# A change to a kernel

A Trainium2 kernel in Tile. Each change is traced through the code before it is run; then its result is given, and at the end why.

## The inputs

From the reference program:

~~~python
kernel_name = 'mk_xattn_seq_d4_seqx_r4_b4bd35'
~~~

The reference program's inputs, by name, type and shape:

~~~text
x: float32 [4, 512, 512]
ctx_2048: float32 [4, 512, 512]
mask_Bx1xSxS2_ff0: float32 [4, 1, 512, 512]
mask_BxS2_ik0: int32 [4, 512]
L0_xattn_Wq: float32 [512, 512]
L0_xattn_bq: float32 [512]
L0_xattn_Wk: float32 [512, 128]
L0_xattn_bk: float32 [128]
L0_xattn_Wv: float32 [512, 128]
L0_xattn_bv: float32 [128]
L0_xattn_Wo: float32 [512, 512]
L0_xattn_bo: float32 [512]
L0_xattn_gamma: float32 [512]
L0_xattn_beta: float32 [512]
L1_xattn_ln1_w: float32 [512]
L1_xattn_ln1_b: float32 [512]
L1_xattn_ln2_w: float32 [512]
L1_xattn_ln2_b: float32 [512]
L1_xattn_maa_x: float32 [512]
L1_xattn_maa_w: float32 [512]
L1_xattn_maa_k: float32 [512]
L1_xattn_maa_v: float32 [512]
L1_xattn_maa_r: float32 [512]
L1_xattn_maa_g: float32 [512]
L1_xattn_maa_w1: float32 [512, 160]
L1_xattn_maa_w2: float32 [5, 32, 512]
L1_xattn_time_decay: float32 [512]
L1_xattn_decay_w1: float32 [512, 64]
L1_xattn_decay_w2: float32 [64, 512]
L1_xattn_faaaa: float32 [32, 16, 1]
L1_xattn_Wr: float32 [512, 512]
L1_xattn_Wk: float32 [512, 512]
L1_xattn_Wv: float32 [512, 512]
L1_xattn_Wg: float32 [512, 512]
L1_xattn_Wo: float32 [512, 512]
L1_xattn_gn_w: float32 [512]
L1_xattn_gn_b: float32 [512]
L1_xattn_fmaa_k: float32 [512]
L1_xattn_fmaa_r: float32 [512]
L1_xattn_fWk: float32 [512, 512]
L1_xattn_fWr: float32 [512, 512]
L1_xattn_fWv: float32 [512, 512]
L2_xattn_ln1_w: float32 [512]
L2_xattn_ln1_b: float32 [512]
L2_xattn_ln2_w: float32 [512]
L2_xattn_ln2_b: float32 [512]
L2_xattn_maa_x: float32 [512]
L2_xattn_maa_w1: float32 [512, 160]
L2_xattn_maa_w2: float32 [5, 32, 512]
L2_xattn_maa_stack: float32 [5, 512]
L2_xattn_time_decay: float32 [512]
L2_xattn_decay_w1: float32 [512, 64]
L2_xattn_decay_w2: float32 [64, 512]
L2_xattn_faaaa: float32 [32, 16]
L2_xattn_Wr: float32 [512, 512]
L2_xattn_Wk: float32 [512, 512]
L2_xattn_Wv: float32 [512, 512]
L2_xattn_Wg: float32 [512, 512]
L2_xattn_Wo: float32 [512, 512]
L2_xattn_gn_w: float32 [512]
L2_xattn_gn_b: float32 [512]
L2_xattn_ffn_maa_k: float32 [512]
L2_xattn_ffn_maa_r: float32 [512]
L2_xattn_ffn_Wk: float32 [512, 512]
L2_xattn_ffn_Wr: float32 [512, 512]
L2_xattn_ffn_Wv: float32 [512, 512]
L3_xattn_q_w: float32 [512, 512]
L3_xattn_q_b: float32 [512]
L3_xattn_kv_w: float32 [512, 1024]
L3_xattn_kv_b: float32 [1024]
L3_xattn_out_w: float32 [512, 512]
L3_xattn_out_b: float32 [512]
L3_xattn_postnorm_w: float32 [512]
L3_xattn_mlp_w1: float32 [512, 2048]
L3_xattn_mlp_b1: float32 [2048]
L3_xattn_mlp_w2: float32 [2048, 512]
L3_xattn_mlp_b2: float32 [512]
~~~

## The kernel

This version passes the check below. Parts that the changes do not touch are left out, as marked.

~~~python
from contextlib import ExitStack
import concourse.bass as bass
import concourse.tile as tile
from concourse import mybir
from concourse._compat import with_exitstack
from concourse.masks import make_identity
F32 = mybir.dt.float32
I32 = mybir.dt.int32
AF = mybir.ActivationFunctionType
ALU = mybir.AluOpType
AX = mybir.AxisListType
PSUM = bass.MemoryType.PSUM
P = 128
B, L, C = 4, 512, 512
KC = C // P
LT = L // P
HS = 16
TS = 256
BUFS = {"mix": 4, "cx": 3}
NW = 4
NVEC = 15
(V_MAAX, V_MAA, V_DECAY, V_LN1W, V_LN1B, V_GNW, V_GNB, V_LN2W, V_LN2B, V_FK, V_FR) = (
# ... lines 23 to 25 left out
def tile_xattn_rwkv_perceiver(ctx: ExitStack, tc: tile.TileContext, t: dict, out: bass.AP):
    nc = tc.nc
    const = ctx.enter_context(tc.tile_pool(name="const", bufs=1))
    xpool = ctx.enter_context(tc.tile_pool(name="xres", bufs=1))
    wpool = ctx.enter_context(tc.tile_pool(name="w", bufs=NW))
    ident = const.tile([P, P], F32, name="ident")
    make_identity(nc, ident)
    mhalf = const.tile([P, TS // 4], F32, name="mhalf")
    nc.gpsimd.memset(mhalf, -0.5)
    def group_mask(n, name):
        g = P // n
        m = const.tile([P, n], F32, name=name)
        nc.gpsimd.memset(m, 1.0)
        nc.gpsimd.affine_select(
            out=m, in_=m, compare_op=ALU.is_ge, fill=0.0, base=0, pattern=[[-g, n]], channel_multiplier=1
        )
        nc.gpsimd.affine_select(
            out=m, in_=m, compare_op=ALU.is_ge, fill=0.0, base=g - 1, pattern=[[g, n]], channel_multiplier=-1
        )
        return m
    mask16 = group_mask(8, "mask16")
    xn = [[xpool.tile([P, C], F32, name=f"x_{b}_{lt}") for lt in range(LT)] for b in range(B)]
    def load_w(src, name):
        w = wpool.tile([P, KC, C], F32, tag="w", name=name)
        nc.sync.dma_start(w, src.rearrange("(k p) n -> p k n", p=P))
        return w
    def row_bcast(pool, src, n, name):
        r = pool.tile([P, n], F32, name=name)
        nc.sync.dma_start(r, src[None, :].to_broadcast([P, n]))
        return r
    def mm(ps, pairs):
        for i, (lhsT, rhs) in enumerate(pairs):
            nc.tensor.matmul(ps, lhsT, rhs, start=(i == 0), stop=(i == len(pairs) - 1))
    def inv_sqrt(pool, var, n, scale, eps, tag):
        r = pool.tile([P, n], F32, tag=tag, name=tag)
        nc.vector.tensor_scalar(r, var, scale, eps, ALU.mult, ALU.add)
        nc.gpsimd.tensor_tensor(r, r, mhalf[:, :n], ALU.pow)
        return r
    def layer_norm(pool, tiles, eps, dst):
        n = len(tiles)
        mv = pool.tile([P, n, 2], F32, tag="ln_mv", name="ln_mv")
        for i, x in enumerate(tiles):
            st = pool.tile([P, 6], F32, tag="ln_st", name="ln_st", bufs=2)
            nc.vector.bn_stats(st, x)
            nc.vector.bn_aggr(mv[:, i, :], st)
        rstd = inv_sqrt(pool, mv[:, :, 1], n, 1.0, eps, "ln_rs")
        for i, x in enumerate(tiles):
            nc.vector.tensor_scalar(dst[i], x, mv[:, i, 0:1], rstd[:, i : i + 1], ALU.subtract, ALU.mult)
    def layer0():
        NG, NKV, HD = 4, 8, 16
        NR = 4
        with (
            tc.tile_pool(name="l0c", bufs=1) as cp,
            tc.tile_pool(name="l0b", bufs=2) as bp,
            tc.tile_pool(name="l0s", bufs=2) as sp,
            tc.tile_pool(name="l0ps", bufs=6, space=PSUM) as ps_s,
            tc.tile_pool(name="l0pt", bufs=1, space=PSUM) as ps_t,
            tc.tile_pool(name="l0po", bufs=1, space=PSUM) as ps_o,
        ):
            wk = cp.tile([P, KC, P], F32, name="wk")
            nc.sync.dma_start(wk, t["L0_Wk"].rearrange("(k p) n -> p k n", p=P))
            bk = cp.tile([P, 1], F32, name="bk")
            nc.sync.dma_start(bk, t["L0_bk"][:, None])
            bq = cp.tile([P, NG], F32, name="bq")
            nc.sync.dma_start(bq, t["L0_bq"])
            wq = wv = wo = bv = bo = gamma = beta = None
            par = mask16.rearrange("p (r a) -> p a r", a=2)
            pm2 = cp.tile([P, 2], F32, name="pm2")
            nc.vector.tensor_reduce(pm2, par, AX.X, ALU.add)
            bkm = cp.tile([P, 2], F32, name="bkm")
            nc.vector.tensor_scalar(bkm, pm2, bk, None, ALU.mult)
            one2 = cp.tile([P, 2], F32, name="one2")
            first = ident.rearrange("p (r a c) -> p a r c", a=2, c=HD)[:, :, :, 0]
            nc.vector.tensor_reduce(one2, first, AX.X, ALU.add)
            for a in range(2):
                nc.vector.tensor_tensor(bkm[:, a : a + 1], bkm[:, a : a + 1], one2[:, 1 - a : 2 - a], ALU.add)
            nc.vector.tensor_scalar(bq, bq, 0.25, None, ALU.mult)
            mxs = cp.tile([P, 2, LT, P], F32, name="mxs")
            nc.gpsimd.memset(mxs, 0.0)
            st = {}
            def loads(b):
                nonlocal wq, wv, bv
                d = st[b] = {"q": [None] * NG, "nm": [None] * LT, "nmT": [None] * LT, "o2": None}
                cT = d["cT"] = bp.tile([P, KC, L], F32, tag="cT", name="cT", bufs=1)
                nc.sync.dma_start(cT, t["ctxT"][:, b * L : (b + 1) * L].rearrange("(k p) n -> p k n", p=P))
                yield
                if wq is None:
                    wq = load_w(t["L0_Wq"], "l0_wq")
                xT = d["xT"] = bp.tile([P, KC, L], F32, tag="xT", name="xT", bufs=1)
                nc.sync.dma_start(xT, t["xT"][:, b * L : (b + 1) * L].rearrange("(k p) n -> p k n", p=P))
                if wv is None:
                    wv = cp.tile([P, KC, P], F32, name="wv")
                    nc.sync.dma_start(wv, t["L0_Wv"].rearrange("(k p) n -> p k n", p=P))
                    bv = row_bcast(cp, t["L0_bv"], P, "bv")
                yield
            def mask(b, lt):
                nm = st[b]["nm"][lt] = bp.tile([P, L], F32, tag="nm", name="nm", bufs=5)
                nc.sync.dma_start(nm, t["mask0"][b, 0, lt * P : (lt + 1) * P, :])
            def residual(b):
                nonlocal wo, bo, gamma, beta
                if wo is None:
                    wo = load_w(t["L0_Wo"], "l0_wo")
                    bo = row_bcast(cp, t["L0_bo"], C, "bo")
                    gamma = row_bcast(cp, t["L0_gamma"], C, "gamma")
                    beta = row_bcast(cp, t["L0_beta"], C, "beta")
                for lt in range(LT):
                    nc.sync.dma_start(xn[b][lt], t["x"][b, lt * P : (lt + 1) * P, :])
            def keys(b):
                d = st[b]
                km = d["km"] = bp.tile([P, 2, L], F32, tag="km", name="km")
                pk = ps_s.tile([P, L], F32, tag="s", name="pk")
                mm(pk, [(wk[:, k, :], d["cT"][:, k, :]) for k in range(KC)])
                for a in range(2):
                    nc.scalar.activation(
                        km[:, a, :], pk, AF.Identity, bias=bkm[:, a : a + 1], scale=pm2[:, a : a + 1]
                    )
            def vals(b):
                d = st[b]
                vp = d["vp"] = bp.tile([P, LT, NKV, 2 * HD], F32, tag="vp", name="vp")
                nc.gpsimd.memset(vp, 0.0)
                nc.gpsimd.memset(vp[:, :, :, HD : HD + 1], 1.0)
                pv = ps_s.tile([P, LT, NKV, HD], F32, tag="s", name="pv")
                for s in range(LT):
                    mm(
                        pv[:, s].rearrange("p h d -> p (h d)"),
                        [(d["cT"][:, k, s * P : (s + 1) * P], wv[:, k, :]) for k in range(KC)],
                    )
                for s in range(LT):
                    nc.vector.tensor_tensor(
                        vp[:, s, :, :HD], pv[:, s], bv.rearrange("p (h d) -> p h d", d=HD), ALU.add
                    )
            def query(b, g):
                d = st[b]
                q = d["q"][g] = bp.tile([P, L], F32, tag="q", name="q", bufs=3)
                pq = ps_s.tile([P, L], F32, tag="s", name="pq")
                mm(pq, [(wq[:, k, g * P : (g + 1) * P], d["xT"][:, k, :]) for k in range(KC)])
                nc.scalar.activation(q, pq, AF.Identity, bias=bq[:, g : g + 1], scale=0.25)
            def maskT(b, s):
                d = st[b]
                pt = ps_s.tile([P, L], F32, tag="s", name="ptm")
                for lt in range(LT):
                    nc.tensor.transpose(pt[:, lt * P : (lt + 1) * P], d["nm"][lt][:, s * P : (s + 1) * P], ident)
                nmT = d["nmT"][s] = bp.tile([P, L], F32, tag="nmT", name="nmT", bufs=5)
                nc.scalar.copy(nmT, pt)
            def scores(u):
                b, g, a, lt = u
                d = st[b]
                ps = []
                for r in range(NR):
                    rs = slice(32 * r, 32 * r + 32)
                    psc = ps_s.tile([P, L], F32, tag="s", name="psc")
                    nc.tensor.matmul(
                        psc,
                        d["q"][g][rs, lt * P : (lt + 1) * P],
                        d["km"][rs, a, :],
                        start=True,
                        stop=True,
                        tile_position=(32 * r, 0),
                    )
                    ps.append(psc)
                for r in range(NR):
                    sc = sp.tile([P, L], F32, tag="sc", name="sc", bufs=2)
                    c = 32 * r + HD * (1 - a)
                    nc.vector.tensor_tensor_reduce(
                        sc, ps[r], d["nm"][lt], 1.0, -3.0e38, ALU.add, ALU.max, mxs[:, a, lt, c : c + 1]
                    )
            def lowered(u):
                b, g, a, _ = u
                d = st[b]
                pt = ps_t.tile([P, LT, P], F32, tag="t", name="pmx")
                for lt in range(LT):
                    nc.tensor.transpose(pt[:, lt, :], mxs[:, a, lt, :], ident)
                q2 = d["q2"] = sp.tile([P, L], F32, tag="q2", name="q2")
                nc.vector.tensor_tensor(q2, d["q"][g], pt.rearrange("p l q -> p (l q)"), ALU.subtract)
            def turned(u, s, aT):
                b, g, a, _ = u
                d = st[b]
                w = sp.tile([P, NR, L], F32, tag="aT", name="aT", bufs=5)
                aT.append(w)
                nmT = d["nmT"][s]
                n = 1
                for r in range(NR):
                    rs = slice(32 * r, 32 * r + 32)
                    pst = ps_s.tile([P, L], F32, tag="s", name="pst")
                    nc.tensor.matmul(
                        pst,
                        d["km"][rs, a, s * P : (s + 1) * P],
                        d["q2"][rs, :],
                        start=True,
                        stop=True,
                        tile_position=(32 * r, 0),
                    )
                    if r < n:
                        nc.vector.tensor_tensor(w[:, r, :], pst, nmT, ALU.add)
                    else:
                        nc.scalar.copy(w[:, r, :], pst)
                nc.gpsimd.tensor_tensor(
                    w[:, n:, :], w[:, n:, :], nmT[:, None, :].to_broadcast([P, NR - n, L]), ALU.add
                )
            def weights(s, aT):
                w = aT[s].rearrange("p r l -> p (r l)")
                nc.scalar.activation(w, w, AF.Exp)
            def values(u, aT, po, ss):
                b, g, a, _ = u
                for s in ss:
                    for r in range(NR):
                        nc.tensor.matmul(
                            po[32 * r : 32 * r + 32, :],
                            st[b]["vp"][:, s, 2 * r + a, :],
                            aT[s][:, r, :],
                            start=(s == 0),
                            stop=(s == LT - 1),
                            tile_position=(0, 32 * r),
                        )
            def outputs(u, po):
                b, g, a, _ = u
                d = st[b]
                o1 = sp.tile([P, L], F32, tag="o1", name="o1")
                nc.scalar.copy(o1, po)
                yield
                if d["o2"] is None:
                    d["o2"] = [
                        sp.tile([P, NR, 2, NG, HD], F32, tag="o2", name="o2", bufs=2 * LT) for _ in range(LT)
                    ]
                pn = ps_t.tile([P, LT, NR, 2 * HD], F32, tag="t", name="pn")
                for lt in range(LT):
                    nc.tensor.transpose(
                        pn[:, lt].rearrange("p r d -> p (r d)"), o1[:, lt * P : (lt + 1) * P], ident
                    )
                rs = sp.tile([P, LT, NR], F32, tag="rs", name="rs")
                nc.vector.reciprocal(rs, pn[:, :, :, HD])
                for lt in range(LT):
                    nc.vector.tensor_tensor(
                        d["o2"][lt][:, :, a, g, :],
                        pn[:, lt, :, :HD],
                        rs[:, lt, :, None].to_broadcast([P, NR, HD]),
                        ALU.mult,
                    )
            def finish(b, lt):
                o2 = st[b]["o2"][lt].rearrange("p r a g d -> p (r a g d)")
                pt = ps_t.tile([P, KC, P], F32, tag="t", name="pt2")
                for k in range(KC):
                    nc.tensor.transpose(pt[:, k, :], o2[:, k * P : (k + 1) * P], ident)
                y = sp.tile([P, KC, P], F32, tag="o1", name="o3")
                nc.scalar.copy(y, pt)
                yield
                pp = ps_s.tile([P, C], F32, tag="s", name="pp")
                mm(pp, [(y[:, k, :], wo[:, k, :]) for k in range(KC)])
                x = xn[b][lt]
                nc.gpsimd.tensor_tensor(x, x, bo, ALU.add)
                nc.vector.tensor_tensor(x, pp, x, ALU.add)
                yield
                layer_norm(sp, [x], 1e-6, [x])
                nc.gpsimd.tensor_tensor(x, x, gamma, ALU.mult)
                nc.gpsimd.tensor_tensor(x, x, beta, ALU.add)
            units = [(b, g, a, lt) for b in range(B) for g in range(NG) for a in range(2) for lt in range(LT)]
            NU = len(units) // B
            todo = {}
            def later(i, f, *args):
                todo.setdefault(i, []).append(lambda: f(*args))
            def values_of(u, aT, ss, box):
                if ss[0] == 0:
                    box.append(ps_o.tile([P, L], F32, tag="o", name="po"))
                values(u, aT, box[0], ss)
            def spread(i, gen):
                if next(gen, NU) is None:
                    later(i + 1, spread, i + 1, gen)
            for b in range(B):
                o = b * NU
                ld = loads(b)
                if b == 0:
                    for _ in ld:
                        pass
                    for lt in range(LT):
                        mask(b, lt)
                    keys(b)
                    query(b, 0)
                    vals(b)
                    for s in range(LT):
                        maskT(b, s)
                    later(0, residual, b)
                else:
                    later(o - 29, next, ld)
                    later(o - 10, next, ld)
                    later(o - 8, keys, b)
                    later(o - 6, vals, b)
                    later(o - 3, query, b, 0)
                    for s in range(LT):
                        later(o - 3 + s, mask, b, s)
                    for s in range(LT):
                        later(o + 2 + s, maskT, b, s)
                    later(o + 2, residual, b)
                for g in range(1, NG):
                    later(o + NG * 2 * g - 4, query, b, g)
                for lt in range(LT):
                    n = o + NU + 8 + 2 * lt + lt // 2
                    later(n, lambda n=n, b=b, lt=lt: spread(n, finish(b, lt)))
            for i in range(len(units) + 21):
                if i < len(units):
                    u = units[i]
                    scores(u)
                    if u[3] == LT - 1:
                        aT, box = [], []
                        later(i + 1, lowered, u)
                        for s in range(LT):
                            later(i + 2 + s, turned, u, s, aT)
                        for s in range(LT):
                            later(i + 3 + s, weights, s, aT)
                        later(i + 6, values_of, u, aT, (0, 1), box)
                        later(i + 7, values_of, u, aT, (2, 3), box)
                        later(i + 7, lambda i=i, u=u, box=box: spread(i + 7, outputs(u, box[0])))
                for f in todo.pop(i, []):
                    f()
    def recurrent():
        E = mybir.EngineType
        with tc.manual_schedule(engines={E.PE, E.DVE, E.Activation, E.Pool}):
            recurrent_layers()
    def recurrent_layers():
        NI = 4
        NT = TS // P
        units = [(li, b, hf) for li in (1, 2) for b in range(B) for hf in range(L // TS)]
        orders = {1: "wkvrg", 2: "kwvrg"}
        G = 2 * NI
        EARLY, SOON, MID, LATE = range(4)
        with (
            tc.tile_pool(name="rl", bufs=1) as lp,
            tc.tile_pool(name="rm", bufs=2) as mp,
            tc.tile_pool(name="rs", bufs=2) as sp,
            tc.tile_pool(name="rpv", bufs=1, space=PSUM) as pvr,
            tc.tile_pool(name="rpy", bufs=1, space=PSUM) as pyp,
            tc.tile_pool(name="rpp", bufs=3, space=PSUM) as pp,
        ):
            k32 = group_mask(32, "k32")
            ksel = lp.tile([P, 4, 32], F32, name="ksel")
            nc.vector.tensor_copy(ksel, k32[:, None, :].to_broadcast([P, 4, 32]))
            kself = ksel.rearrange("p a h -> p (a h)")
            g32 = lp.tile([P, 32], F32, name="g32")
            nc.vector.tensor_reduce(g32, ident.rearrange("p (a h) -> p h a", a=4), AX.X, ALU.add)
            gm32 = lp.tile([P, 32], F32, name="gm32")
            nc.vector.tensor_scalar(gm32, g32, 1.0 / HS, None, ALU.mult)
            vsel = lp.tile([P, 32, 4], F32, name="vsel")
            nc.vector.tensor_copy(vsel, g32[:, :, None].to_broadcast([P, 32, 4]))
            vself = vsel.rearrange("p h a -> p (h a)")
            gsel = lp.tile([P, 4, 32], F32, name="gsel")
            nc.vector.tensor_copy(gsel, g32[:, None, :].to_broadcast([P, 4, 32]))
            gself = gsel.rearrange("p a h -> p (a h)")
            gmean = lp.tile([P, P], F32, name="gmean")
            nc.vector.tensor_scalar(gmean, gself, 1.0 / HS, None, ALU.mult)
            W = [lp.tile([P, 8, TS + 1], F32, name=f"W{i}") for i in range(2)]
            for w_ in W:
                nc.gpsimd.memset(w_[:, :, 0:1], 0.0)
            rp = lp.tile([P, TS], F32, name="rp")
            nc.gpsimd.memset(rp, 0.0)
            stT = lp.tile([P, KC, B, 2], F32, name="stT")
            nc.sync.dma_start(stT, t["stT"].rearrange("(k p) b r -> p k b r", p=P))
            small = {}
            def load_small(li):
                n = f"L{li}_"
                d = small[li] = {}
                vec = d["vec"] = lp.tile([P, KC, NVEC], F32, tag="vec", name=n + "vec", bufs=2)
                nc.sync.dma_start(vec, t[n + "vec"].rearrange("(k p) v -> p k v", p=P))
                vk = d["vk"] = lp.tile([P, NI, NVEC], F32, tag="veck", name=n + "veck", bufs=2)
                nc.sync.dma_start(vk, t[n + "vec"].rearrange("(p i) v -> p i v", i=NI))
                u = d["u"] = lp.tile([P, NI], F32, tag="u", name=n + "u", bufs=2)
                nc.sync.dma_start(u, t[n + "u"].rearrange("h (a i) -> (h a) i", i=NI))
                vp = lp.tile([P, NI, NVEC], F32, tag="vecp", name=n + "vecp", bufs=1)
# ... lines 392 to 395 left out
                gn = d["gn"] = lp.tile([P, NI, 2], F32, tag="gnv", name=n + "gn", bufs=2)
                nc.vector.tensor_scalar(gn, vp[:, :, V_GNW : V_GNB + 1], 0.5, None, ALU.mult)
                w1 = d["w1"] = lp.tile([P, KC, 160], F32, tag="w1", name=n + "w1")
                nc.sync.dma_start(w1, t[n + "maa_w1"].rearrange("(k p) n -> p k n", p=P))
                w2 = d["w2"] = lp.tile([P, C], F32, tag="w2", name=n + "w2")
                nc.sync.dma_start(w2, t[n + "maa_w2"][0:4].rearrange("f d c -> (f d) c"))
                dw1 = d["dw1"] = lp.tile([P, KC, 64], F32, tag="dw1", name=n + "dw1")
                nc.sync.dma_start(dw1, t[n + "decay_w1"].rearrange("(k p) n -> p k n", p=P))
                dw2 = d["dw2"] = lp.tile([96, C], F32, tag="dw2", name=n + "dw2")
                nc.sync.dma_start(dw2[:64, :], t[n + "decay_w2"])
                nc.sync.dma_start(dw2[64:, :], t[n + "maa_w2"][4])
            def perm(w, i):
                return w.rearrange("p (m i) -> p i m", i=NI)[:, i]
            def flat(a):
                return a.rearrange("p a l -> p (a l)")
            def stats(tag, tiles):
                mv = sp.tile([P, NT, 2], F32, tag="mv_" + tag, name="ln_mv")
                for i, x in enumerate(tiles):
                    s6 = sp.tile([P, 6], F32, tag="ln_st", name="ln_st", bufs=4)
                    nc.vector.bn_stats(s6, x)
                    nc.vector.bn_aggr(mv[:, i, :], s6)
                nm = mv[:, :, 0]
                nc.vector.tensor_scalar(nm, nm, -1.0, None, ALU.mult)
                rstd = inv_sqrt(sp, mv[:, :, 1], NT, 1.0, 1e-5, "rs_" + tag)
                nc.gpsimd.tensor_tensor(nm, nm, rstd, ALU.mult)
                return nm, rstd
            def scaled(tag, tiles, nm, rstd):
                z = mp.tile([P, NT, C], F32, tag=tag, name="z", bufs=BUFS[tag])
                for i, x in enumerate(tiles):
                    nc.scalar.activation(
                        z[:, i], x, AF.Identity, bias=nm[:, i : i + 1], scale=rstd[:, i : i + 1]
                    )
                return z
            def turned(z, vec, xa, wi, bi):
                for k in range(0, KC, 2):
                    pt = pp.tile([P, 2, NT, P], F32, tag="p", name="ptn")
                    for a in range(2):
                        for i in range(NT):
                            nc.tensor.transpose(pt[:, a, i, :], z[:, i, (k + a) * P : (k + a + 1) * P], ident)
                    for a in range(2):
                        nc.scalar.activation(
                            xa[:, k + a, 1:],
                            pt[:, a].rearrange("p i l -> p (i l)"),
                            AF.Identity,
                            bias=vec[:, k + a, bi : bi + 1],
                            scale=vec[:, k + a, wi : wi + 1],
                        )
            st = {}
            def mixes(q):
                li, b, hf = units[q]
                n = f"L{li}_"
                if li not in small:
# ... lines 448 to 452 left out
                xa = mp.tile([P, KC, TS + 1], F32, tag="xa", name="xa", bufs=1)
                tiles = xn[b][hf * NT : (hf + 1) * NT]
                nm, rstd = stats("mix", tiles)
                yield -10, EARLY
                z = scaled("mix", tiles, nm, rstd)
                yield -9, EARLY
                turned(z, vec, xa, V_LN1W, V_LN1B)
                nc.scalar.copy(xa[:, :, 0], stT[:, :, b, 1] if hf == 0 else st[q - 1]["last"])
                last = d["last"] = sp.tile([P, KC], F32, tag="last", name="last")
# ... lines 462 to 464 left out
                sx = mp.tile([P, KC, TS], F32, tag="sx", name="sx", bufs=1)
                nc.gpsimd.tensor_tensor(sx, xa[:, :, :TS], cur, ALU.subtract)
                yield -9, LATE
                mix = mp.tile([P, KC, TS], F32, tag="mix", name="mixx", bufs=BUFS["mix"])
                for k in range(KC):
                    nc.vector.scalar_tensor_tensor(
                        mix[:, k], sx[:, k], vec[:, k, V_MAAX : V_MAAX + 1], cur[:, k], ALU.mult, ALU.add
                    )
                yield -8, EARLY
                th = sp.tile([P, 2, TS], F32, tag="th", name="th", bufs=1)
                pm = pp.tile([P, TS], F32, tag="p", name="pm")
                mm(pm, [(c["w1"][:, k, :P], mix[:, k, :]) for k in range(KC)])
                nc.scalar.activation(th[:, 0, :], pm, AF.Tanh)
                pm = pp.tile([P, TS], F32, tag="p", name="pm")
# ... lines 479 to 489 left out
                def second(pair):
                    for x in pair:
                        ms[x] = mp.tile([P, KC, TS], F32, tag="mix", name="mix_" + x, bufs=BUFS["mix"])
                    for k in range(0, KC, 2):
                        pms = {x: pp.tile([P, 2, TS], F32, tag="p", name="pmm") for x in pair}
# ... lines 495 to 512 left out
                def mixed(pair):
                    for x in pair:
                        nc.vector.tensor_tensor(ms[x], ms[x], sx, ALU.mult)
                        nc.gpsimd.tensor_tensor(ms[x], ms[x], cur, ALU.add)
                def product(x):
                    dst = d[x] = mp.tile(full, F32, tag="o_" + x, name="o_" + x)
                    wx = load_w(t[n + "W" + x], n + "w" + x)
                    for i in range(0, NI, 2):
                        pm = pp.tile([P, 2, TS], F32, tag="p", name="pm")
# ... lines 522 to 535 left out
                        if x == "g":
                            nc.scalar.activation(dst[:, i : i + 2, :], pm, AF.Tanh, scale=0.5)
                            gates.append((flat(dst[:, i : i + 2, :]), flat(pm)))
                            continue
                        nc.scalar.copy(dst[:, i : i + 2, :], pm)
# ... lines 541 to 553 left out
                pm = pp.tile([P, TS], F32, tag="p", name="pm")
                mm(pm[:64], [(c["dw1"][:, k], ms["w"][:, k, :]) for k in range(KC)])
                td = sp.tile([64, TS], F32, tag="td", name="td", bufs=1)
# ... lines 557 to 559 left out
                dst = d["w"] = mp.tile(full, F32, tag="o_w", name="o_w")
                for i in range(0, NI, 2):
                    pm = pp.tile([P, 2, TS], F32, tag="p", name="pm")
# ... lines 563 to 577 left out
                ruk = mp.tile(full, F32, tag="mix", name="ruk", bufs=BUFS["mix"])
                product("r")
                if hf == 0:
                    S = d["S"] = sp.tile([P, NI, HS], F32, tag="S", name="S")
# ... lines 582 to 588 left out
                for dst, pm in gates:
                    nc.vector.scalar_tensor_tensor(dst, dst, 1.0, pm, ALU.add, ALU.mult)
                nc.gpsimd.tensor_tensor(ruk, ruk, d["k"], ALU.mult)
                yield 0, EARLY
                pm = pp.tile([P, TS], F32, tag="p", name="al")
                mm(pm, [(kself, ruk[:, i, :]) for i in range(NI)])
                al = sp.tile([P, TS], F32, tag="al", name="al", bufs=1)
                nc.scalar.copy(al, pm)
                yield 0, LATE
                y = d["y"] = mp.tile(full, F32, tag="y", name="y")
                nc.gpsimd.tensor_tensor(y, d["v"], al[:, None, :].to_broadcast(full), ALU.mult)
            vrs = {}
            def repeated(q, e):
                vr = vrs[q, e] = pvr.tile([P, 4, 2, TS], F32, tag="vr", name="vr")
                v = st[q]["v"]
                for a in range(4):
                    rs = slice(32 * a, 32 * a + 32)
                    nc.tensor.matmul(
                        vr[:, a].rearrange("p f l -> p (f l)"),
                        vself[rs],
                        flat(v[rs, 2 * e : 2 * e + 2, :]),
                        start=True,
                        stop=True,
# ... lines 612 to 614 left out
            def begun(g):
                q, e, i = place(g)
                d = st[q]
                if units[q][2]:
                    d["S"] = st[q - 1]["S"]
                nc.scalar.activation(
                    W[g % 2][:, :, 1:], d["w"][:, i : i + 1, :].to_broadcast([P, 8, TS]), AF.Exp, scale=-1.0
                )
                kv = kvs[g] = mp.tile([P, 8, TS + 1], F32, tag="kv", name="kv")
                nc.scalar.copy(quarters(kv)[:, :, :, 0], states(q)[:, i, e])
            def place(g):
                q, j = divmod(g, G)
                return q, j // NI, j % NI
            def quarters(kv):
                return kv.rearrange("p (q f) l -> p q f l", f=2)
            def states(q):
                return st[q]["S"].rearrange("p i (q e f) -> p i e q f", e=2, f=2)
            def scan(g):
# ... lines 633 to 635 left out
                nc.vector.tensor_tensor(
                    kv[:, :, 1:],
                    vrs[q, e].rearrange("p q f l -> p (q f) l"),
                    d["k"][:, i : i + 1, :].to_broadcast(full),
                    ALU.mult,
                )
                nc.vector.tensor_tensor_scan(flat(kv), flat(W[g % 2]), flat(kv), 0.0, ALU.mult, ALU.add)
                nc.vector.tensor_tensor(
                    kv[:, :, :TS], kv[:, :, :TS], d["r"][:, i : i + 1, :].to_broadcast(full), ALU.mult
                )
            def summed(g):
                q, e, i = place(g)
                d = st[q]
                kv = kvs.pop(g)
                if units[q][2] == 0:
                    nc.scalar.copy(states(q)[:, i, e], quarters(kv)[:, :, :, TS])
                if i == 0:
                    d["py"] = pyp.tile([P, 2, TS], F32, tag="y", name="py")
# ... lines 654 to 662 left out
            def taken(g):
                q, e, i = place(g)
                ye = st[q]["y"][:, 2 * e : 2 * e + 2, :]
                nc.vector.tensor_tensor(ye, st[q]["py"], ye, ALU.add)
            def outputs(q):
                li, b, hf = units[q]
                n = f"L{li}_"
                c, d = small[li], st[q]
                y = d["y"]
                NQ = TS // 4
                full = [P, NI, TS]
                pm = pp.tile([P, TS], F32, tag="p", name="pmean")
                mm(pm, [(gmean, y[:, i, :]) for i in range(NI)])
                mean = sp.tile([P, TS], F32, tag="mean", name="mean", bufs=1)
                nc.scalar.copy(mean, pm)
                yield 9, LATE
                nc.vector.tensor_tensor(y, y, mean[:, None, :].to_broadcast(full), ALU.subtract)
                yield 10, EARLY
                sq = mp.tile(full, F32, tag="cx", name="sq", bufs=BUFS["cx"])
                nc.scalar.activation(sq, y, AF.Square)
                yield 10, SOON
                var = pp.tile([P, NQ], F32, tag="p", name="var")
# ... lines 685 to 694 left out
                yield 10, LATE
                rstd = inv_sqrt(sp, var, NQ, 1.0, 1e-5, "gn_rs")
                yield 12, LATE
                for a in range(4):
                    rs = slice(32 * a, 32 * a + 32)
                    nc.scalar.copy(rp[rs, NQ * a : NQ * a + NQ], rstd[rs])
                yield 13, EARLY
                pm = pp.tile([P, TS], F32, tag="p", name="pbc")
                mm(pm, [(gself, rp)])
                bc = sp.tile([P, TS], F32, tag="mean", name="bc", bufs=1)
                nc.scalar.copy(bc, pm)
                yield 13, LATE
                nc.vector.tensor_tensor(y, y, bc[:, None, :].to_broadcast(full), ALU.mult)
                yield 14, EARLY
                for i in range(NI):
                    nc.scalar.activation(
                        y[:, i, :], y[:, i, :], AF.Identity, bias=c["gn"][:, i, 1:2], scale=c["gn"][:, i, 0:1]
                    )
                nc.gpsimd.tensor_tensor(y, y, d["g"], ALU.mult)
                yield 15, MID
                wo = wpool.tile([P, NI, C], F32, tag="w", name=n + "wo")
# ... lines 716 to 720 left out
                for lt in range(NT):
                    pm = pp.tile([P, C], F32, tag="p", name="pm")
                    mm(pm, [(y[:, i, lt * P : (lt + 1) * P], wo[:, i, :]) for i in range(NI)])
                    pms.append(pm)
                yield 15, LATE
                for lt in range(NT):
                    x = xn[b][hf * NT + lt]
                    nc.vector.tensor_tensor(x, pms[lt], x, ALU.add)
            def channels(q):
                li, b, hf = units[q]
                n = f"L{li}_"
                vec, d = small[li]["vec"], st[q]
                xs = xn[b][hf * NT : (hf + 1) * NT]
                nm, rstd = stats("cx", xs)
                yield 21, EARLY
                z = scaled("cx", xs, nm, rstd)
                yield 22, EARLY
                xc = mp.tile([P, KC, TS + 1], F32, tag="xc", name="xc", bufs=1)
                turned(z, vec, xc, V_LN2W, V_LN2B)
                nc.scalar.copy(xc[:, :, 0], stT[:, :, b, 0] if hf == 0 else st[q - 1]["lastc"])
                last = d["lastc"] = sp.tile([P, KC], F32, tag="lastc", name="lastc")
# ... lines 742 to 744 left out
                sx = mp.tile([P, KC, TS], F32, tag="sxc", name="sxc", bufs=1)
                nc.gpsimd.tensor_tensor(sx, xc[:, :, :TS], cur, ALU.subtract)
                def shifted(name, i):
                    dst = mp.tile([P, KC, TS], F32, tag="cx", name=name, bufs=BUFS["cx"])
                    for k in range(KC):
                        nc.scalar.activation(dst[:, k], sx[:, k], AF.Copy, scale=vec[:, k, i : i + 1])
                    nc.gpsimd.tensor_tensor(dst, dst, cur, ALU.add)
                    return dst
                yield 23, EARLY
# ... lines 754 to 757 left out
                kk = mp.tile([P, KC, TS], F32, tag="cx", name="kk", bufs=BUFS["cx"])
                fk = load_w(t[n + "fWk"], n + "fk")
                for m in range(0, KC, 2):
                    pm = pp.tile([P, 2, TS], F32, tag="p", name="pm")
# ... lines 762 to 769 left out
                for lt in range(NT):
                    pr = pp.tile([P, C], F32, tag="p", name="pr")
                    mm(pr, [(xr[:, k, lt * P : (lt + 1) * P], fr[:, k, :]) for k in range(KC)])
                    prs.append(pr)
                for lt in range(NT):
                    nc.scalar.activation(rr[:, lt], prs[lt], AF.Tanh, scale=0.5)
# ... lines 776 to 778 left out
                for lt in range(NT):
                    ls = slice(lt * P, (lt + 1) * P)
                    pv = pp.tile([P, C], F32, tag="p", name="pv")
                    mm(pv, [(kk[:, k, ls], fv[:, k, :]) for k in range(KC)])
                    pvs.append(pv)
                yield 26, LATE
                for lt in range(NT):
                    nc.vector.scalar_tensor_tensor(rr[:, lt], rr[:, lt], 1.0, pvs[lt], ALU.add, ALU.mult)
                yield 27, LATE
                for lt in range(NT):
                    nc.gpsimd.tensor_tensor(xs[lt], xs[lt], rr[:, lt], ALU.add)
            steps = {}
            def follow(q, at, gen):
                g, ph = at
                steps.setdefault((G * q + g, ph), []).append((q, gen))
            for q in range(len(units)):
                follow(q, (-11, LATE), mixes(q))
                follow(q, (9, EARLY), outputs(q))
                follow(q, (19, LATE), channels(q))
            end = G * len(units)
            for g in range(-11, end + 28):
                if g == -1:
# ... lines 801 to 805 left out
                if 0 <= g < end:
                    scan(g)
                for ph in (EARLY, SOON, MID, LATE):
                    for q, gen in steps.pop((g, ph), ()):
                        at = next(gen, None)
# ... lines 811 to 816 left out
    def layer3():
        NH, HD, N = 16, 32, 2 * L
        NB = N // P
        NR = 4
        T2 = 2 * P
        with (
            tc.tile_pool(name="l3c", bufs=1) as cp,
            tc.tile_pool(name="l3b", bufs=1) as bp,
            tc.tile_pool(name="l3s", bufs=2) as sp,
            tc.tile_pool(name="l3ps", bufs=4, space=PSUM) as ps_s,
            tc.tile_pool(name="l3pt", bufs=2, space=PSUM) as ps_t,
            tc.tile_pool(name="l3po", bufs=1, space=PSUM) as ps_o,
        ):
            cols = cp.tile([P, KC, 3], F32, name="cols3")
            nc.sync.dma_start(cols, t["L3_cols"].rearrange("(k p) v -> p k v", p=P))
            nc.vector.tensor_scalar(cols[:, :, 0], cols[:, :, 0], -1.0 / HD, None, ALU.mult)
            vb = cp.tile([P, KC], F32, name="vb")
            nc.sync.dma_start(vb, t["L3_vb"].rearrange("(k p) -> p k", p=P))
            ob = row_bcast(cp, t["L3_ob"], C, "ob")
            b1 = cp.tile([P, 4 * KC], F32, name="b1")
# ... lines 837 to 839 left out
            def begin(b):
                d = st[b]
                cT = d["cT"] = bp.tile([P, KC, L], F32, tag="cT", name="cT")
                nc.sync.dma_start(cT, t["ctxT"][:, b * L : (b + 1) * L].rearrange("(k p) n -> p k n", p=P))
                mi = bp.tile([P, L], I32, tag="mi", name="mi")
                nc.sync.dma_start(mi, t["mask3"][b : b + 1, :].to_broadcast([P, L]))
                nm = d["nm"] = bp.tile([P, 2, L], F32, tag="nm", name="nm", bufs=2)
                nc.vector.tensor_scalar(nm[:, 0], mi, 0.0, 1e30, ALU.is_equal, ALU.mult)
                nc.gpsimd.memset(nm[:, 1], 0.0)
                xT = d["xT"] = bp.tile([P, KC, L], F32, tag="xT", name="xT")
                for k in range(KC):
                    pt = ps_s.tile([P, L], F32, tag="s", name="ptx")
# ... lines 852 to 856 left out
            def prep(b, m):
# ... lines 858 to 860 left out
                for x in "qkv":
                    w3[x] = bp.tile([P, KC, P], F32, tag="w3" + x, name="w3" + x, bufs=2)
                    nc.sync.dma_start(w3[x], t["L3_W" + x][:, ms].rearrange("(k p) n -> p k n", p=P))
                q = d["q", m] = bp.tile([P, L], F32, tag="q", name="q", bufs=2)
                pm = ps_s.tile([P, L], F32, tag="s", name="pq")
# ... lines 866 to 868 left out
                kT = d["k", m] = bp.tile([P, 2, L], F32, tag="kT", name="kT", bufs=2)
                v = d["v", m] = bp.tile([P, NB, P], F32, tag="v", name="v", bufs=2)
                for a, src in enumerate((d["cT"], d["xT"])):
                    pm = ps_s.tile([P, L], F32, tag="s", name="pk")
# ... lines 873 to 875 left out
                    pm = ps_s.tile([P, LT, P], F32, tag="s", name="pv")
# ... lines 877 to 880 left out
            def scores(g, a):
                b, m, lt = g
                d = st[b]
                if a == 0:
                    d["mx"] = sp.tile([P, 2, NR], F32, tag="mx", name="mx", bufs=3)
                    d["sm"] = sp.tile([P, NR], F32, tag="sm", name="sm", bufs=3)
                    d["sc"] = [sp.tile([P, 2, L], F32, tag="sc", name="sc", bufs=8) for _ in range(NR)]
                mx = d["mx"]
                ps = []
                for r in range(NR):
                    rs = slice(32 * r, 32 * r + 32)
                    psc = ps_s.tile([P, L], F32, tag="s", name="psc")
                    nc.tensor.matmul(
                        psc,
                        d["q", m][rs, lt * P : (lt + 1) * P],
                        d["k", m][rs, a, :],
                        start=True,
                        stop=True,
                        tile_position=(32 * r, 0),
                    )
                    ps.append(psc)
                for r in range(NR):
                    nc.vector.tensor_tensor_reduce(
                        d["sc"][r][:, a, :],
                        ps[r],
                        d["nm"][:, a, :],
                        1.0,
                        mx[:, 0, r : r + 1] if a else 3.0e38,
                        ALU.add,
                        ALU.min,
                        mx[:, a, r : r + 1],
                    )
            def weights(g):
                d = st[g[0]]
                mx, sm, scs = d["mx"], d["sm"], d["sc"]
                rs = sp.tile([P, NR], F32, tag="rs", name="rs", bufs=3)
                for r in range(NR):
                    sc = scs[r].rearrange("p a l -> p (a l)")
                    nc.scalar.activation(
                        sc, sc, AF.Exp, bias=mx[:, 1, r : r + 1], scale=-1.0, accum_out=sm[:, r : r + 1]
                    )
                    nc.vector.reciprocal(rs[:, r : r + 1], sm[:, r : r + 1])
                    nc.gpsimd.tensor_scalar(sc, sc, rs[:, r : r + 1], 0.0, ALU.mult, ALU.add)
                return scs
            def turned(g, scs, ss, po):
                for s in ss:
                    pt = ps_t.tile([P, NR, P], F32, tag="t", name="pt")
                    for r in range(NR):
                        nc.tensor.transpose(pt[:, r, :], scs[r][:, s // LT, s % LT * P : (s % LT + 1) * P], ident)
                    aT = sp.tile([P, NR, P], F32, tag="aT", name="aT", bufs=6)
                    if s > 4:
                        nc.vector.tensor_copy(aT, pt)
                    else:
                        nc.scalar.copy(aT, pt)
                    sums.append((g, s, aT, po))
            sums = []
            def values():
                for g, s, aT, po in sums:
                    b, m, lt = g
                    v = st[b]["v", m]
                    for r in range(NR):
                        nc.tensor.matmul(
                            po[32 * r : 32 * r + 32, :],
                            v[:, s, 32 * r : 32 * r + 32],
                            aT[:, r, :],
                            start=(s == 0),
                            stop=(s == NB - 1),
                            tile_position=(0, 32 * r),
                        )
                    if s == NB - 1:
                        attended(g, po)
                sums.clear()
            def attended(g, po):
                b, m, lt = g
                d = st[b]
                if "y" not in d:
                    d["y"] = bp.tile([P, KC, L], F32, tag="y", name="y")
                nc.scalar.activation(d["y"][:, m, lt * P : (lt + 1) * P], po, AF.Identity, bias=vb[:, m : m + 1])
            def finish(b):
# ... lines 960 to 963 left out
                for lt in range(LT):
                    pm = ps_s.tile([P, C], F32, tag="s", name="pout")
                    mm(pm, [(y[:, k, lt * P : (lt + 1) * P], wo[:, k, :]) for k in range(KC)])
                    x = xn[b][lt]
                    ao = sp.tile([P, C], F32, tag="ao", name="ao", bufs=4)
                    nc.vector.tensor_tensor(ao, pm, ob, ALU.add)
                    nc.vector.tensor_tensor(ao, ao, x, ALU.add)
                    sq = sp.tile([P, C], F32, tag="sq", name="sq", bufs=1)
                    ss = sp.tile([P, 1], F32, tag="ss", name="ss")
# ... lines 973 to 978 left out
                for h in range(L // T2):
                    nT = bp.tile([P, KC, T2], F32, tag="nT", name="nT", bufs=2)
                    for k in range(0, KC, 2):
                        pt = ps_s.tile([P, 2, 2, P], F32, tag="s", name="ptn")
# ... lines 983 to 997 left out
                for h in range(L // T2):
                    nT = nTs[h]
                    for j in range(4):
                        m1 = load_w(t["L3_W1"][:, j * C : (j + 1) * C], f"l3_m1_{j}")
                        hT = bp.tile([P, KC, T2], F32, tag="hT", name="hT", bufs=2)
                        for m in range(0, KC, 2):
                            pm = ps_s.tile([P, 2, T2], F32, tag="s", name="ph")
# ... lines 1005 to 1013 left out
                        for i in range(2):
                            lt = 2 * h + i
                            pm = ps_s.tile([P, C], F32, tag="s", name="po2")
# ... lines 1017 to 1021 left out
            def chain(*gens):
                for x in gens:
                    yield from x
            def piece(*gens):
                return any(next(x, NB) is None for x in gens)
# ... lines 1027 to 1032 left out
            for i, g in enumerate(groups + [None]):
# ... lines 1034 to 1045 left out
                if old:
                    po = ps_o.tile([P, P], F32, tag="o", name="po", bufs=2)
# ... lines 1048 to 1110 left out
def kernel(**inputs):
# ... lines 1112 to 1116 left out
    for name, a in _layout({k: np.asarray(v) for k, v in inputs.items()}).items():
        arrays[f"in_{name}"] = a
        aps[name] = nc.dram_tensor(f"in_{name}", a.shape, mybir.dt.from_np(a.dtype), kind="ExternalInput").ap()
    out = nc.dram_tensor("out", (B, L, C), F32, kind="ExternalOutput").ap()
# ... lines 1121 to 1125 left out
~~~

## The check

Each version is built for the chip and then run in the instruction-level simulator with its race detector on. The run must end, and the outputs must be finite and agree with the reference within bounds. A version can fail by a data race, a semaphore race, a deadlock, NaN or inf, wrong values, a read of memory that it has not written, or a refusal by the build. The simulator fills memory that was never written with NaN and refuses most reads of bytes that still belong to an earlier tile. Tile gives a tile its slot at its first write; tiles of one tag take their slots in the order in which the code first writes them, while other ready work may be reordered; a deadlock over slots is found when the kernel is built. The race detector takes semaphore waits and drains, with what follows from them, as order. Queue order serves between TensorE's matmuls and transposes, except in the row-tile case below; on another engine it does not order a compute instruction's write after an earlier compute instruction's read, whatever the distance. It also counts as data races, when nothing orders them, two engines on one PSUM bank and 32-partition quadrant, reads included; two matmuls from different row tiles of one tiling mode into one bank and quadrant; and two Pool instructions in which different Q7 cores both read or both write the same 16 partitions, the cores being counted from each operand's start partition. A wait on an engine's compute instruction covers its earlier compute instructions. Most reads of SBUF or PSUM bytes last written under another tensor's name are refused, padding included.

## Change 1, to the kernel above

~~~diff
--- before.py
+++ after.py
@@ -242,16 +242,17 @@
                 d = st[b]
                 o1 = sp.tile([P, L], F32, tag="o1", name="o1")
                 nc.scalar.copy(o1, po)
-                yield
+                yield 1, PIECE
+                pn = ps_t.tile([P, LT, NR, 2 * HD], F32, tag="t", name="pn")
+                for lt in range(LT):
+                    nc.tensor.transpose(
+                        pn[:, lt].rearrange("p r d -> p (r d)"), o1[:, lt * P : (lt + 1) * P], ident
+                    )
+                yield 0, LAST
                 if d["o2"] is None:
                     d["o2"] = [
                         sp.tile([P, NR, 2, NG, HD], F32, tag="o2", name="o2", bufs=2 * LT) for _ in range(LT)
                     ]
-                pn = ps_t.tile([P, LT, NR, 2 * HD], F32, tag="t", name="pn")
-                for lt in range(LT):
-                    nc.tensor.transpose(
-                        pn[:, lt].rearrange("p r d -> p (r d)"), o1[:, lt * P : (lt + 1) * P], ident
-                    )
                 rs = sp.tile([P, LT, NR], F32, tag="rs", name="rs")
                 nc.vector.reciprocal(rs, pn[:, :, :, HD])
                 for lt in range(LT):
@@ -262,34 +263,45 @@
                         ALU.mult,
                     )
             def finish(b, lt):
+                x = xn[b][lt]
+                nc.gpsimd.tensor_tensor(x, x, bo, ALU.add)
                 o2 = st[b]["o2"][lt].rearrange("p r a g d -> p (r a g d)")
                 pt = ps_t.tile([P, KC, P], F32, tag="t", name="pt2")
                 for k in range(KC):
                     nc.tensor.transpose(pt[:, k, :], o2[:, k * P : (k + 1) * P], ident)
                 y = sp.tile([P, KC, P], F32, tag="o1", name="o3")
                 nc.scalar.copy(y, pt)
-                yield
+                yield 2, PIECE
                 pp = ps_s.tile([P, C], F32, tag="s", name="pp")
                 mm(pp, [(y[:, k, :], wo[:, k, :]) for k in range(KC)])
-                x = xn[b][lt]
-                nc.gpsimd.tensor_tensor(x, x, bo, ALU.add)
+                yield 0, LAST
                 nc.vector.tensor_tensor(x, pp, x, ALU.add)
-                yield
-                layer_norm(sp, [x], 1e-6, [x])
+                yield 1, LAST
+                mv = sp.tile([P, 2], F32, tag="ln_mv", name="ln_mv")
+                s6 = sp.tile([P, 6], F32, tag="ln_st", name="ln_st")
+                nc.vector.bn_stats(s6, x)
+                nc.vector.bn_aggr(mv, s6)
+                rstd = inv_sqrt(sp, mv[:, 1:2], 1, 1.0, 1e-6, "ln_rs")
+                yield 1, LAST
+                nc.vector.tensor_scalar(x, x, mv[:, 0:1], rstd, ALU.subtract, ALU.mult)
                 nc.gpsimd.tensor_tensor(x, x, gamma, ALU.mult)
                 nc.gpsimd.tensor_tensor(x, x, beta, ALU.add)
+            EXP, PIECE, TURN, LAST = range(4)
             units = [(b, g, a, lt) for b in range(B) for g in range(NG) for a in range(2) for lt in range(LT)]
             NU = len(units) // B
             todo = {}
-            def later(i, f, *args):
-                todo.setdefault(i, []).append(lambda: f(*args))
+            def later(i, ph, f, *args):
+                todo.setdefault((i, ph), []).append(lambda: f(*args))
+            def spread(i, gen):
+                at = next(gen, None)
+                if at:
+                    later(i + at[0], at[1], spread, i + at[0], gen)
             def values_of(u, aT, ss, box):
                 if ss[0] == 0:
                     box.append(ps_o.tile([P, L], F32, tag="o", name="po"))
                 values(u, aT, box[0], ss)
-            def spread(i, gen):
-                if next(gen, NU) is None:
-                    later(i + 1, spread, i + 1, gen)
+            def outputs_of(i, u, box):
+                spread(i, outputs(u, box[0]))
             for b in range(B):
                 o = b * NU
                 ld = loads(b)
@@ -300,42 +312,40 @@
                         mask(b, lt)
                     keys(b)
                     query(b, 0)
-                    vals(b)
+                    later(0, PIECE, vals, b)
                     for s in range(LT):
-                        maskT(b, s)
-                    later(0, residual, b)
+                        later(1 + s, PIECE, maskT, b, s)
                 else:
-                    later(o - 29, next, ld)
-                    later(o - 10, next, ld)
-                    later(o - 8, keys, b)
-                    later(o - 6, vals, b)
-                    later(o - 3, query, b, 0)
+                    later(o - 29, LAST, next, ld)
+                    later(o - 10, LAST, next, ld)
+                    later(o - 8, PIECE, keys, b)
+                    later(o - 6, PIECE, vals, b)
+                    later(o - 2, PIECE, query, b, 0)
                     for s in range(LT):
-                        later(o - 3 + s, mask, b, s)
-                    for s in range(LT):
-                        later(o + 2 + s, maskT, b, s)
-                    later(o + 2, residual, b)
+                        later(o - 4 + s, LAST, mask, b, s)
+                        later(o + 2 + s, PIECE, maskT, b, s)
+                later(o + 2, LAST, residual, b)
                 for g in range(1, NG):
-                    later(o + NG * 2 * g - 4, query, b, g)
+                    later(o + 8 * g - 4, PIECE, query, b, g)
                 for lt in range(LT):
-                    n = o + NU + 8 + 2 * lt + lt // 2
-                    later(n, lambda n=n, b=b, lt=lt: spread(n, finish(b, lt)))
-            for i in range(len(units) + 21):
+                    n = o + NU + (12, 14, 16, 20)[lt]
+                    later(n, PIECE, lambda n=n, b=b, lt=lt: spread(n, finish(b, lt)))
+            for i in range(len(units) + 26):
                 if i < len(units):
                     u = units[i]
                     scores(u)
                     if u[3] == LT - 1:
                         aT, box = [], []
-                        later(i + 1, lowered, u)
+                        later(i + 1, EXP, lowered, u)
                         for s in range(LT):
-                            later(i + 2 + s, turned, u, s, aT)
-                        for s in range(LT):
-                            later(i + 3 + s, weights, s, aT)
-                        later(i + 6, values_of, u, aT, (0, 1), box)
-                        later(i + 7, values_of, u, aT, (2, 3), box)
-                        later(i + 7, lambda i=i, u=u, box=box: spread(i + 7, outputs(u, box[0])))
-                for f in todo.pop(i, []):
-                    f()
+                            later(i + 2 + s, TURN, turned, u, s, aT)
+                            later(i + 3 + s, EXP, weights, s, aT)
+                        later(i + 6, PIECE, values_of, u, aT, (0, 1), box)
+                        later(i + 8, PIECE, values_of, u, aT, (2, 3), box)
+                        later(i + 9, EXP, outputs_of, i + 9, u, box)
+                for ph in (EXP, PIECE, TURN, LAST):
+                    for f in todo.pop((i, ph), []):
+                        f()
     def recurrent():
         E = mybir.EngineType
         with tc.manual_schedule(engines={E.PE, E.DVE, E.Activation, E.Pool}):
~~~

### Trace

1. The diff, hunk by hunk.
 - `outputs`: the `pn` transposes (pool `l0pt`, tag "t", bufs=1) move ahead of the `o2` allocation, with `yield 1, PIECE` before them and `yield 0, LAST` after.
 - `finish`: `x + bo` moves to the front. The yields become (2, PIECE), (0, LAST), (1, LAST), (1, LAST). `layer_norm` is written inline with `mv` [P, 2], `s6` and `rstd`. Tags "t", "o1", "s", "ln_mv", "ln_st" and "ln_rs" are touched.
 - The scheduler: `todo` is keyed by `(i, ph)`, with phases EXP, PIECE, TURN, LAST run in that order. `spread` takes its delay from the yield, and `outputs_of` is new.
 - Batch set-up: `vals`, `maskT`, `mask`, `query`, `residual` and `finish` get new indices and phases.
 - Unit loop: `lowered` and `weights` go to EXP, `turned` to TURN, `values_of` to PIECE at i+6 and i+8, `outputs_of` to EXP at i+9. The loop has 26 extra trips instead of 21.

2. Can a piece be lost by being added to a list already popped? The yields give EXP to (i+1, PIECE), PIECE to (i, LAST), PIECE to (i+2, PIECE) and LAST to (i+1, LAST). Each target comes later than the running phase, so `todo.pop((i, ph), [])` finds it. The last `finish` starts at 96+32+20 = 148. It goes on at 150 PIECE, 150 LAST, 151 and 152, and the loop reaches 153. The phase names are closure variables, assigned by `EXP, PIECE, TURN, LAST = range(4)` before any generator runs.

3. Tag "t" has one bank-sized slot. Units with lt = 3 have i ≡ 3 mod 4.
 - `pmx` is written and read inside `lowered` at i+1 ≡ 0, EXP.
 - `pn` is written at i+10 ≡ 1, PIECE, and read at that index's LAST.
 - `pt2` is written and copied in one piece at 44, 46, 48 and 52, all ≡ 0 or 2.
 Nothing else takes "t" between the writing and the reading of `pn`, since `turned` uses tag "s".

4. Tag "o" has one slot. `po` is first written at i+6 PIECE, completed at i+8, and copied at i+9 EXP. The next `po` begins at i+10 PIECE, after the copy in code order. The line `box.append(ps_o.tile(...))` precedes `box[0]`.

5. Tag "o1" has two slots. Take batch 0.
 - `o1` is written at 44 EXP and read at 45. `o3` of lt 0 is written at 44 PIECE and read at 46.
 - `o3` of lt 1 is written at 46 and read at 48 PIECE. The next `o1` is written at 48 EXP and read at 49.
 - `o3` of lt 2 is written at 48 PIECE. The list there holds `finish(0, 2)` first, registered at set-up, and the continuation of lt 1 second.
 So the copy into lt 2's `o3` comes in code before lt 1's matmul, while both slots are held. Does this close a cycle? For its data and its slot, the matmul `mm(pp, ...)` of lt 1 needs only its `y`, `wo` and an "s" slot. The "s" tiles ahead of it at index 48 are the four `psc`, freed by the DVE reductions, and none depends on lt 2's copy. That matmul is ready work, so it can run first, free the slot, and let the copy follow. It costs a stall, and the printed lines give no cycle.

6. Masks. `mask(b, s)` runs at o-4+s LAST with five "nm" slots. Mask 0 takes the fifth. Mask s takes the old tile s-1, last read by `scores` at o-5+s, one index earlier. `maskT(b, s)` at o+2+s reuses the old `nmT[s-1]`, last read by `turned` at o+s. Batch 0's `maskT` runs at 1..4, ahead of the first `turned` at 5.

7. "aT" has five slots: `turned` at i+2+s, `weights` at i+3+s, `values` at i+6 and i+8. The next unit's s=1 at i+7 takes the slot freed at i+6, and its s=3 at i+9 takes the slot freed at i+8. Every claim follows its release in code.

8. Other moved reads. `query(b, 0)` at o-2 follows the `xT` load at o-10. `query(b-1, 3)` reads the old `xT` at o-12, before that load. `vals(0)` at index 0 comes before the first `values` at 9 and before `loads(1)` at 3. The last `o2` write is at o+41 LAST, before `finish` at o+44. `residual` at o+2 loads `x` and `bo` well before `x + bo`. `rstd` [P, 1] and `mv[:, 0:1]` are legal pointer scalars of one dtype.

9. The phase order also alters state held by name. `lowered` executes `q2 = d["q2"] = sp.tile([P, L], F32, tag="q2", name="q2")`, with d = `st[b]`, shared by all units of a batch. `turned` looks it up when called: `d["q2"][rs, :]`. Can a later unit replace the entry before the earlier unit has finished its four `turned` calls?
 - Unit i = 3 (g 0, a 0): `lowered` at (4, EXP), `turned` s = 0, 1, 2, 3 at 5, 6, 7, 8, phase TURN.
 - Unit i = 7 (g 0, a 1): `lowered` at (8, EXP).
 At index 8 EXP runs before TURN, so `d["q2"]` already names unit 7's tile when unit 3's s = 3 call reads it. Before the change one list served index 8. `turned(u, 3)` had been registered at i = 3 and `lowered` at i = 7, so `turned` came first.

10. A middle trip: i = 11 (g 1, a 0) has its s = 3 at 13 TURN, and unit 15's `lowered` runs at 13 EXP. For i = 7 (g 0, a 1) the replacement at 12 comes from unit 11, with the other head group's `q`. The only units spared are the last of each batch, whose successor belongs to another `st[b]`. So 7 of 8 units per batch are hit.

11. What the values become. For s = 3, the last 128 keys, `d["km"][rs, a, ...]` multiplies a `q2` lowered by the maximum of the other parity, and sometimes of another g. With the same g, the row that should carry `q - max` keeps plain `q`, and the maximum is subtracted on a real key channel instead. The exponentials for a quarter of the keys are then off by factors that do not cancel against the other three quarters in `rs`. The tile is fully written, so no unwritten bytes are read. Tile orders the actual accesses, so no race arises. The exponents have no evident path to overflow at ordinary magnitudes, though the draw of the inputs is not printed.

12. Weighing. The overwritten `d["q2"]` is certain on every schedule, because it is fixed while the code is traced. The "o1" inversion of step 5 is only a possible build fault and appears to resolve. The left-out lines of `_layout` and the recurrent layers do not bear on this. The forecast is a run that ends with finite but wrong outputs, starting in layer 0's attention.

Verdict before the run: it gives wrong values (chance of passing: 3 in 100).

### Result

The version produced NaN or inf.

~~~text
NonfiniteError: dt.float32@aT_437_set:[[2048, 128], [1, 2048]]_acted has 30669 nonfinite elements, 11.699295043945313%
~~~

## Trying a fix

Step 9 found the overwritten `d["q2"]`. The message names an `aT` tile, 128 partitions by 2048 columns, after `AF.Exp`: 30669 of 262144 elements, 11.699%, are nonfinite. The other parity's maximum multiplies a real key channel, so large positive exponents overflow, against step 11's expectation.

~~~diff
--- before.py
+++ after.py
@@ -196,5 +196,5 @@
                 for lt in range(LT):
                     nc.tensor.transpose(pt[:, lt, :], mxs[:, a, lt, :], ident)
-                q2 = d["q2"] = sp.tile([P, L], F32, tag="q2", name="q2")
+                q2 = d["q2", g, a] = sp.tile([P, L], F32, tag="q2", name="q2")
                 nc.vector.tensor_tensor(q2, d["q"][g], pt.rearrange("p l q -> p (l q)"), ALU.subtract)
             def turned(u, s, aT):
@@ -211,5 +211,5 @@
                         pst,
                         d["km"][rs, a, s * P : (s + 1) * P],
-                        d["q2"][rs, :],
+                        d["q2", g, a][rs, :],
                         start=True,
                         stop=True,
~~~

Each `turned` call now finds the tile of its own g and a, so all four key blocks use one maximum. The two "q2" slots suffice: unit 3's tile is last read at 8 TURN, unit 7's is written at 8 EXP, and unit 11's reuses the first slot at 12 EXP. No space is added. The build got past slot allocation, but the stopped run could hide a later race. Chance of passing: 92 in 100.

The patched version passed the check.

The pass confirms that giving each unit its own `q2` entry is enough, and that no other fault was hiding behind the overflow in this check; the try named only the product on a key channel, but the maximum missing from its own row also raises the exponents, and the run does not show which of the two made them overflow. The patched version was not run on a chip. The patch cures the fault, with the change's phases and overlap kept. Moving `lowered` to `(i + 1, LAST)` would also restore the order, but gives up its EXP place.

## Why change 1 failed

A Python name is resolved while the code is traced: `d["q2"]` yields whichever tile the latest executed assignment left, and the wrong operand is then fixed in the instructions, so a chip would be harmed too. This comes from the code.

The trace in hindsight. Steps 9 and 10 reached the cause; step 11 chose the wrong outcome. It said "The exponents have no evident path to overflow at ordinary magnitudes", although the inputs were unprinted and it had just noted that the row "keeps plain `q`". The printed `mxs[:, a, lt, c : c + 1]`, `one2` and `lowered` show that this subtraction is what bounds the argument of `AF.Exp`. A maximum on a key channel adds a product of either sign, with no bound in the printed lines. Step 12's forecast of finite but wrong outputs rested on step 11 and was wrong with it.

Step 10 has a wrong number: unit 11's s = 3 is at 11+2+3 = 16 TURN, and unit 15's `lowered` is at 16 EXP, not both at 13. The conclusion, 7 of 8 units per batch, stands.

The "o1" order that step 5 questioned is unchanged in the patched version, which passed, so it gave no deadlock there.

To carry over. When rescheduling can move the write of a Python name or dictionary entry ahead of an earlier unit's last lookup of it, list where each runs in traced order. If the entry carries the maximum subtracted before an exponential and nothing else bounds the argument, count overflow among the likely outcomes, beside finite wrong values.
